# Four graph layers: two aggregations, mixed attention, and four-head masked attention

A Trainium2 kernel in raw Bass, and a series of changes to it. Each change is traced through the code, then its result is given.

The kernel runs four graph layers over 4096 nodes of 128 features as separate instruction streams for SP, PE, ACT, Pool and DVE, ordered by semaphore counts. Layers 0 and 1 go through `NC` = 8 blocks of `CW` = 512 columns: PE aggregates and applies the weights, DVE and ACT finish each block, and Pool computes the inverse roots. Layer 2 goes through `HC` = 16 windows of 256 rows, with `UNITS` = 8 score units per window, a softmax, a mix with the graph columns and a normalisation. Layer 3 first projects queries, keys and values in eight blocks, then handles `STEPS` = 8 tiles (four heads times two) per window. The helper `lagged` gives PE, ACT, Pool and DVE a common pass structure with double-buffered tiles in most phases, and each pass waits for counts that grow by a fixed amount per block or window.

## The inputs

The reference program's inputs, by name, type and shape:

~~~text
x: float32 [4096, 128]
adj: float32 [4096, 4096]
L0_gnn_t: float32 [1]
L0_gnn_alpha: float32 [1]
L0_gnn_W: float32 [128, 128]
L0_gnn_b: float32 [128]
L1_gnn_kernel: float32 [128, 128]
L1_gnn_bias: float32 [128]
L2_gnn_t: float32 []
L2_gnn_alpha: float32 []
L2_gnn_beta: float32 []
L3_gnn_Wq: float32 [128, 128]
L3_gnn_bq: float32 [128]
L3_gnn_Wk: float32 [128, 128]
L3_gnn_bk: float32 [128]
L3_gnn_Wv: float32 [128, 128]
L3_gnn_bv: float32 [128]
L3_gnn_Ws: float32 [128, 128]
L3_gnn_bs: float32 [128]
L3_gnn_Wb: float32 [384, 1]
~~~

## The kernel

This version passes the check below. Parts that the changes do not touch are left out, as marked.

~~~python
from contextlib import ExitStack
import concourse.bass as bass
from concourse import mybir
F32 = mybir.dt.float32
F32R = mybir.dt.float32r
BF16 = mybir.dt.bfloat16
ALU = mybir.AluOpType
ACT = mybir.ActivationFunctionType
AX = mybir.AxisListType
P = 128
N = 4096
D = 128
NT = N // P
CW = 512
NC = N // CW
CT = CW // P
GROUPS = 4
GT = NT // GROUPS
HW = 256
HC = N // HW
HT = HW // P
QW = 1024
NQ = N // QW
HEADS, C = 4, 32
EPS = 1e-5
MASKED = -1.0e30
FLOOR = -1.0e29
def wait(eng, sem, value):
    if isinstance(value, int) and value <= 0:
        return
    eng.wait_ge(sem, value)
def apart(eng, passed):
    eng.sem_inc(passed, 1)
class Chain:
    def __init__(self, eng, sem, per):
        self.eng, self.sem, self.per = eng, sem, per
    def round(self, j):
        self.base, self.k = self.per * j, 0
    def add(self, ins):
        ins.then_inc(self.sem, 1)
        self.k += 1
    def sync(self):
        self.eng.wait_ge(self.sem, self.base + self.k)
    def link(self, ins):
        self.add(ins)
        self.sync()
    def done(self):
        assert self.k == self.per, (self.k, self.per)
def lagged(eng, n, lag, body, first=2):
    for j in range(first):
        body(j, j % 2)
    with eng.Fori(first // 2, n // 2) as t:
        for b in range(2):
            body(2 * t + b, b)
    for j in range(n, n + lag):
        body(j, j % 2)
def inside(j, n):
    return not isinstance(j, int) or 0 <= j < n
def graph_layers(nc, a):
    ctx = ExitStack()
    with ctx:
        def sem(name):
            return ctx.enter_context(nc.semaphore(name))
        def sb(name, shape, dt=F32, at=ctx):
            return at.enter_context(nc.sbuf_tensor(name, shape, dt))
        def ps(name, shape):
            return ctx.enter_context(nc.psum_tensor(name, shape, F32))
# ... lines 68 to 103 left out
        rest_dram = nc.dram_tensor("rest_dram", (2, HC, P, HW), F32, kind="Internal").ap()
        q_dram = nc.dram_tensor("q_dram", (2, HEADS * C, N), F32, kind="Internal").ap()
# ... lines 106 to 160 left out
        qmax3 = sb("qmax3", [P, 2, NQ + 1], F32, l3)
        negmax3 = sb("negmax3", [P, 2], F32, l3)
        den3 = sb("den3", [P, HEADS, 2, HT], F32, l3)
        dsum = sb("dsum", [P, HEADS, HT], F32, l3)
        dinv = sb("dinv", [P, HEADS, HT], F32, l3)
        dots = sb("dots", [P, 5, HT], F32, l3)
        l3.close()
        x_loaded = [sem(f"x_loaded{g}") for g in range(GROUPS)]
        early_in = sem("early_in")
        N_EARLY = 3
        alpha0_in = sem("alpha0_in")
        late_in = sem("late_in")
        N_LATE = 17
        keep_in = sem("keep_in")
        passed_dve, passed_pool, passed_sp = (sem(f"passed_{e}") for e in ("dve", "pool", "sp"))
        setup_dve = sem("setup_dve")
        setup_act = sem("setup_act")
        setup_pool = sem("setup_pool")
        keep_ready = sem("keep_ready")
        cols_in = [sem(f"cols_in{g}") for g in range(GROUPS)]
# ... lines 181 to 249 left out
        PPA, PPD = 5, 7
        PPM = 7
        UNITS = HT * NQ
        LAG2 = UNITS + 3
        STEPS = HEADS * HT
        QUADS = NT // 4
# ... lines 256 to 264 left out
                    n_act += 1
        assert n_act % 2 == 0
        def tile(jj, s):
            return not isinstance(jj, int) or 0 <= STEPS * jj + s < STEPS * HC
        def order(jj, s, q):
            if s < 0:
                jj, s = jj - 1, s + STEPS
            who, k = take[s, q]
            return who, (n_act if who == "act" else n_dve) * jj + k
        def counts(jj, tiles, quads):
            at = {}
            for s in tiles:
                for q in quads:
                    who, n = order(jj, s, q)
                    at[who] = n + 1
            return at
        def projections_over(eng):
            for b in range(2):
                eng.wait_ge(q_saved[b], 16 * NC // 2)
                eng.wait_ge(skip_saved[b], 16 * 2 * NC // 2)
        def one(ap):
            return ap.rearrange("o p n -> (o p) n")
        block = ctx.enter_context(nc.Block())
        @block.sync
        def _(sp):
            def load_early(dst, src):
                sp.dma_start(dst, src).then_inc(early_in, 16)
            def load_late(dst, src):
                sp.dma_start(dst, src).then_inc(late_in, 16)
            def load_cols(j, g):
                src = a_cols[bass.ds(2 * j, 2), :, g * GT:(g + 1) * GT, :].rearrange("h p m n -> p h m n")
                sp.dma_start(cols[g][:, :, :, :], src).then_inc(cols_in[g], 16)
            def load_keep(j):
                m = bass.ds(CW * j, CW)
                sp.dma_start(keep_xt[:, m], a["x_t"][:, m]).then_inc(keep_in, 16)
            sp.dma_start(alpha0, a["alpha0"].partition_broadcast(P)).then_inc(alpha0_in, 16)
            for g in range(GROUPS):
                m = slice(g * GT * D, (g + 1) * GT * D)
                src = a["x"].rearrange("(t p) d -> p t d", p=P)[:, g * GT:(g + 1) * GT, :]
                sp.dma_start(xa[:, m].rearrange("p (t d) -> p t d", d=D), src).then_inc(x_loaded[g], 16)
                load_cols(0, g)
            load_keep(0)
            load_early(ident[:, :], a["ident"])
            load_early(w0[:, :], a["w0_t"])
            load_early(bias0[:, :], a["b0"].partition_broadcast(P))
            for l in range(2):
# ... lines 311 to 319 left out
                    load_late(gate_w[:, :], a["wb"].partition_broadcast(P))
                    for t, name in ((alpha2, "alpha2"), (beta2, "beta2")):
                        load_late(t, a[name].partition_broadcast(P))
                    for g in range(GROUPS):
                        sp.wait_ge(agg_mm[0], GROUPS * (NC - 1) + g + 1)
                        sp.wait_ge(part_done, GROUPS * (NC - 1) + g + 1)
                        load_cols(0, g)
                with sp.Fori(1, NC) as j:
                    if l == 0:
                        sp.wait_ge(keep_ready, j)
                        load_keep(j)
                    for g in range(GROUPS):
                        sp.wait_ge(agg_mm[l], GROUPS * (j - 1) + g + 1)
                        if l == 0:
                            sp.wait_ge(part_done, GROUPS * (j - 1) + g + 1)
                        load_cols(j, g)
            def load_rows2(jj, i):
                src = one(a_rows[bass.ds(HT * jj + i, 1), :, :])
                sp.dma_start(rows2[i][:, :], src).then_inc(rows2_in[i], 16)
            def body2(jj, b):
                for u in range(UNITS):
                    if u == 0 and inside(jj, HC):
                        wait(sp, sc2_out, UNITS * jj)
                        load_rows2(jj, 1)
                    if u == NQ and inside(jj, HC) and not (isinstance(jj, int) and jj == HC - 1):
                        wait(sp, sc2_out, UNITS * jj + NQ)
                        load_rows2(jj + 1, 0)
                    if inside(jj - 1, HC):
# ... lines 348 to 357 left out
            for jj in (HC - 1, HC):
                body2(jj, 0)
            sp.wait_ge(x3_done, HC)
            def load_q(jj, h):
                src = q_dram[:, C * h:C * h + C, bass.ds(HW * jj, HW)]
                for pair_ in range(2):
                    dst = qs[h][2 * C * pair_:2 * C * pair_ + 2 * C, :].bitcast(F32)
                    sp.dma_start(dst, src).then_inc(q_in[h], 16)
            def load_rows3(jj, n):
                i, k = n // NQ, n % NQ
                src = one(a_rows[bass.ds(HT * jj + i, 1), :, QW * k:QW * k + QW])
                sp.dma_start(rows3[k % 2][:, :], src).then_inc(rows3_in[k % 2], 16)
            def load_rest(jj):
                src = rest_dram[:, bass.ds(jj, 1), :, :].rearrange("w o p n -> (o p) w n")
                sp.dma_start(rest_in[:, :, :], src).then_inc(rest_loaded, 16)
# ... lines 373 to 387 left out
            def step3(jj):
                for h, quarters in enumerate(((0, 1, 2, 3), (4, 5), (6, 7), ())):
                    if not (isinstance(jj, int) and jj == HC - 1):
                        for n in quarters:
                            sp.wait_ge(mask_done, HT * NQ * (jj + 1) + n - 1)
                            load_rows3(jj + 1, n)
                        sp.wait_ge(sc3_mm, NQ * (STEPS * jj + HT * (h + 1)))
                        load_q(jj + 1, h)
                    if h == 1 and not (isinstance(jj, int) and jj == 0):
# ... lines 397 to 406 left out
        def _(pe):
            for l in range(2):
                x_in, w = (xa, w0) if l == 0 else (xb, w1)
                def body(j, b, l=l, x_in=x_in, w=w):
                    def aggregate(groups):
                        if not inside(j, NC):
                            return
                        for g in groups:
                            if g == 0:
                                wait(pe, agg_out[l], j - 1)
                            pe.wait_ge(cols_in[g], 16 * (j + 1 + NC * l))
                            if isinstance(j, int) and j == 0:
                                if l == 0:
                                    pe.wait_ge(x_loaded[g], 16)
                                else:
                                    pe.wait_ge(lin_chain[0], CHAIN01[0] * (g + 1) * GT // CT)
                            for m in range(GT):
                                t = g * GT + m
                                mm = pe.matmul(pair[b][:, 0:CW].rearrange("p (h n) -> p h n", h=2),
                                               x_in[:, t * D:(t + 1) * D], cols[g][:, :, m, :],
                                               start=(t == 0), stop=(t == NT - 1))
                            mm.then_inc(agg_mm[l], 1)
                    aggregate((0,))
                    if inside(j - 1, NC):
                        o = 1 - b
                        if isinstance(j, int) and j == 1:
                            if l == 0:
                                pe.wait_ge(early_in, 16 * N_EARLY)
                                pe.wait_ge(setup_pool, 2)
                            else:
                                pe.wait_ge(late_in, 16 * N_LATE)
                        pe.wait_ge(agg_out[l], j)
                        wait(pe, lin_chain[l], CHAIN01[l] * (j - 2))
                        for i in range(CT):
                            mm = pe.matmul(turned[o][:, i * P:(i + 1) * P], agg[o][:, i * P:(i + 1) * P], w[:, :],
                                           start=True, stop=True)
                        if l == 0:
                            pe.wait_ge(part_added, (GROUPS - 1) * j)
                            if inside(j - 2, NC):
                                pe.wait_ge(lin_chain[0], CHAIN01[0] * (j - 2) + 2)
                            for i in range(CT):
                                mm = pe.matmul(sums[:, i:i + 1], part[o][:, 0, i * P:(i + 1) * P], ones[:, :],
                                               start=True, stop=True)
                        mm.then_inc(lin_mm[l], 1)
                    aggregate(range(1, GROUPS))
                    if l == 1 and inside(j - 1, NC):
                        pe.wait_ge(xn_done, CT * j)
                        wait(pe, lo_done, j - 1)
                        for i in range(CT):
                            mm = pe.transpose(turned[2][:, i * P:(i + 1) * P], xn[:, i * P:(i + 1) * P], ident[:, :])
                        mm.then_inc(xn_turn, 1)
                lagged(pe, NC, 1, body)
            def turn(r, slot, v, s):
                wait(pe, mix_done, r - 1)
                for m in range(2):
                    t = 4 * v + 2 * s + m
                    for i in range(HT):
                        mm = pe.transpose(turned[slot][:, m * HW + i * P:m * HW + (i + 1) * P],
                                          prob[turn.b][i][:, t * P:(t + 1) * P], ident[:, :])
                mm.then_inc(turn2, 1)
            def mix_product(r, v, s, b):
                pe.wait_ge(mix_done, r + 1)
                for m in range(2):
                    t = 4 * v + 2 * s + m
                    mm = pe.matmul(mix_sums[b][:, 0:HW], xa[:, t * D:(t + 1) * D], mix[(2 * v + s) % 4][:, m, :],
                                   start=(t == 0), stop=(t == NT - 1))
                mm.then_inc(mix_mm, 1)
            def body2(jj, b):
                for u in range(UNITS):
                    i, k = divmod(u, NQ)
# ... lines 477 to 480 left out
                    def scores(half_):
                        if not inside(jj, HC):
                            return
                        if half_ == 0:
                            if u == 0:
                                pe.wait_ge(st_done, 2 * (jj + 1))
                            wait(pe, sc2_out, tau - 1)
                        m = slice(k * QW + half_ * CW, k * QW + (half_ + 1) * CW)
# ... lines 489 to 493 left out
                        if half_ == 1:
                            mm.then_inc(sc2_mm, 1)
                    turn.b = (b + (u - LAG2) // UNITS) % 2
                    scores(0)
# ... lines 498 to 502 left out
                    if before:
                        if v == 1:
                            wait(pe, fin2, FIN2 * (c - 1))
                        mix_product(r - 2, (v - 1) % UNITS, 0, (turn.b + (v == 0)) % 2)
                    scores(1)
# ... lines 508 to 510 left out
                        mix_product(r - 1, (v - 1) % UNITS, 1, (turn.b + (v == 0)) % 2)
                    if u == 5 and inside(jj - 2, HC):
                        pe.wait_ge(agg2_out, jj - 1)
                        for i2 in range(HT):
                            mm = pe.transpose(mix_sums[b][:, i2 * P:(i2 + 1) * P], agg2[:, i2 * P:(i2 + 1) * P], ident[:, :])
                        mm.then_inc(nat2, 1)
            pe.wait_ge(lo_done, NC)
            pe.wait_ge(hi_done, NC)
            lagged(pe, HC, 2, body2)
            pe.wait_ge(x3_done, HC)
            def project(j, b):
                c = 1 - b
                if inside(j - 1, NC):
                    pe.wait_ge(x3t_done, j)
                    for n, (o, w) in enumerate(((turned[0], wv), (turned[1], ws))):
                        wait(pe, pp_dve, PPD * (j - 2) + n + 1)
                        for i in range(CT):
                            mm = pe.matmul(o[:, i * P:(i + 1) * P], x3t[c][:, i * P:(i + 1) * P], w[:, :],
                                           start=True, stop=True)
                        mm.then_inc(pp_mm, 1)
                if inside(j, NC):
                    pe.wait_ge(x3c_done, j + 1)
                    wait(pe, x3t_done, j)
                    for i in range(CT):
                        mm = pe.transpose(sums[:, i * P:(i + 1) * P], x3c[b][:, i * P:(i + 1) * P], ident[:, :])
                    mm.then_inc(x3_turn, 1)
                if inside(j - 1, NC):
                    wait(pe, pp_dve, PPD * (j - 2) + 3)
                    pe.matmul(turned[2][:, :], wq[:, :], x3t[c][:, :], start=True, stop=True).then_inc(pp_mm, 1)
                    for h in range(HEADS):
                        wait(pe, pp_dve, PPD * (j - 2) + 4 + h)
                        pe.matmul(banks[h], wk[:, h, :, :].rearrange("d a c -> d (a c)"), x3t[c][:, :],
                                  start=True, stop=True).then_inc(pp_mm, 1)
            lagged(pe, NC, 1, project)
            def scores3(jj, h, i, k):
                s = STEPS * jj + HT * h + i
                if k == 0 and i == 0:
                    pe.wait_ge(q_in[h], 32 * (jj + 1))
                wait(pe, sc3_out, NQ * s + k - 1)
                for half_ in range(2):
                    m = slice(k * QW + half_ * CW, k * QW + (half_ + 1) * CW)
                    mm = pe.matmul(pair[k % 2][:, half_ * CW:(half_ + 1) * CW], qs[h][:, i * P:(i + 1) * P],
                                   keys[h][:, m], start=True, stop=True)
                mm.then_inc(sc3_mm, 1)
            def turns3(jj, s, quads):
                sg = STEPS * jj + s
                for q in quads:
                    if q % 4 == 0:
                        pe.wait_ge(exp3, 2 * sg + q // 4 + 1)
                    who, n = order(jj, s, q)
                    if who == "act":
                        slot = take[s % STEPS, q][1] % 2
                        wait(pe, ev_a, n - 1)
                    else:
                        slot = 2
                        wait(pe, ev_d, n)
                    for m in range(4):
                        t = 4 * q + m
                        mm = pe.transpose(turned[slot][:, m * P:(m + 1) * P],
                                          score[s % 2][:, t * P:(t + 1) * P], ident[:, :])
                    mm.then_inc(turn_a if who == "act" else turn_d, 1)
            def values(jj, g, quads):
                h = g % HEADS
                for q in quads:
                    if q == 0:
                        wait(pe, att_done, HT * (HEADS * jj + g))
                    at = counts(jj, (HT * g, HT * g + 1), (q,))
                    if "act" in at:
                        pe.wait_ge(ev_a, at["act"])
                    if "dve" in at:
                        pe.wait_ge(ev_d, at["dve"])
                    for m in range(4):
                        t = 4 * q + m
                        mm = pe.matmul(sums[C * m:C * m + C, 0:HW], xa[:, t * D + C * h:t * D + C * h + C],
                                       probt[:, t, :], start=(q == 0), stop=(q == QUADS - 1))
                    if q == QUADS - 1:
                        mm.then_inc(pv_mm, 1)
            def head_natural(jj, g):
                gg = HEADS * jj + g
                pe.wait_ge(headt_out, gg + 1)
                for i in range(HT):
                    mm = pe.matmul(sums[:, C * i:C * i + C], headt[:, i * P:(i + 1) * P], stack[:, :],
                                   start=True, stop=True)
                mm.then_inc(head_nat, 1)
            def step3(jj, s):
                h, i = divmod(s, HT)
                def scores(k):
                    if tile(jj, s):
                        scores3(jj, h, i, k)
                def turns(lag, quads):
                    if tile(jj, s - lag):
                        turns3(jj, s - lag, quads)
                def products(lag, quads):
                    if tile(jj, HT * (h - lag)):
                        values(jj, h - lag, quads)
# ... lines 606 to 640 left out
        def _(act):
            def body0(j, b):
                act.wait_ge(keep_in, 16 * (j + 1))
                if isinstance(j, int) and j == 0:
                    act.wait_ge(setup_dve, 1)
                m = bass.ds(CW * j, CW)
                act.activation(keep_xt[:, m], keep_xt[:, m], ACT.Copy, scale=keep0).then_inc(keep_ready, 1)
            lagged(act, NC, 0, body0)
            act.wait_ge(late_in, 16 * N_LATE)
            act.activation(sig_e, alpha2, ACT.Exp, scale=-1.0).then_inc(setup_act, 1)
            def body1(j, b):
# ... lines 652 to 661 left out
                if inside(j - 1, NC):
                    act.wait_ge(xn_turn, j)
                    act.copy(xn_hi[:, bass.ds(CW * (j - 1), CW)], turned[2][:, :]).then_inc(hi_done, 1)
            lagged(act, NC, 1, body1)
            def exp_scale(jj, b, i):
                n = HT * jj + i
                act.wait_ge(max2, n + 1)
                act.activation(prob[b][i][:, :], prob[b][i][:, :], ACT.Exp, bias=negmax2[:, i:i + 1],
                               accum_out=den2[:, i:i + 1]).then_inc(exp2, 1)
                act.wait_ge(exp2, n + 1)
                act.wait_ge(nrm_chain, 3 * (n + 1))
                act.activation(prob[b][i][:, :], prob[b][i][:, :], ACT.Copy,
                               scale=nrm2[:, 2, i:i + 1]).then_inc(scaled2, 1)
            def body2(jj, b):
                if inside(jj - 1, HC):
                    exp_scale(jj - 1, 1 - b, 1)
                if inside(jj - 2, HC):
                    act.wait_ge(mix_mm, 2 * UNITS * (jj - 1))
                    wait(act, nat2, jj - 2)
                    act.copy(agg2[:, :], mix_sums[b][:, 0:HW]).then_inc(agg2_out, 1)
                if inside(jj, HC):
                    exp_scale(jj, b, 0)
            lagged(act, HC, 2, body2)
            act.wait_ge(x3_done, HC)
            def project(j, b):
                if inside(j, NC):
                    wait(act, x3_turn, j - 1)
                    act.copy(x3c[b][:, :], xb[:, bass.ds(CW * j, CW)]).then_inc(x3c_done, 1)
                if inside(j, NC):
                    act.wait_ge(x3_turn, j + 1)
                    wait(act, pp_mm, PPM * (j - 1))
                    act.copy(x3t[b][:, :], sums[:, :]).then_inc(x3t_done, 1)
                if inside(j - 1, NC):
                    c = 1 - b
                    wait(act, q_saved[c], 8 * (j - 1 - c))
                    act.wait_ge(pp_mm, PPM * (j - 1) + 3)
                    act.activation(q_out[c][:, 0, :], turned[2][:, :], ACT.Identity, bias=bq[:, :]).then_inc(pp_act, 1)
                    for h in range(HEADS):
                        act.wait_ge(pp_mm, PPM * (j - 1) + 4 + h)
                        act.activation(keys[h][:, bass.ds(CW * (j - 1), CW)], banks[h], ACT.Identity,
                                       bias=bk[:, h:h + 1]).then_inc(pp_act, 1)
            lagged(act, NC, 1, project)
            def exps(jj, s, half_):
                sg = STEPS * jj + s
                h, i = divmod(s % STEPS, HT)
                if half_ == 0:
                    act.wait_ge(max3, sg + 1)
                m = slice(half_ * N // 2, (half_ + 1) * N // 2)
                act.activation(score[s % 2][:, m], score[s % 2][:, m], ACT.Exp, bias=negmax3[:, s % 2:s % 2 + 1],
                               accum_out=den3[:, h, half_, i:i + 1]).then_inc(exp3, 1)
            def out_of_psum(jj, s, quads):
                for q in quads:
                    who, n = order(jj, s, q)
                    if who == "act":
                        act.wait_ge(turn_a, n + 1)
                        i = s % HT
                        act.copy(probt[:, 4 * q:4 * q + 4, i * P:(i + 1) * P],
                                 turned[take[s % STEPS, q][1] % 2][:, :].rearrange("p (m n) -> p m n", m=4))\
                            .then_inc(ev_a, 1)
            def step3(jj, s):
                h, i = divmod(s, HT)
# ... lines 723 to 747 left out
        def _(pool):
            pool.memset(ones[:, :], 1.0).then_inc(setup_pool, 1)
            pool.memset(half[:, :], -0.5).then_inc(setup_pool, 1)
            pool.wait_ge(setup_pool, 2)
            def inverse_root(out, tmp, in_, least, op, n, sem_, count):
                apart(pool, passed_pool)
                pool.tensor_scalar(tmp, in_, least, None, op).then_inc(sem_, 1)
                pool.wait_ge(sem_, count + 1)
                pool.tensor_tensor(out, tmp, half[:, 0:1].to_broadcast([P, n]), ALU.pow).then_inc(sem_, 1)
            for l in range(2):
                def body(j, b, l=l):
                    def add_sums(groups):
                        if l == 0 and inside(j, NC):
                            for g in groups:
                                pool.wait_ge(part_done, GROUPS * j + g + 1)
                                if g > 1:
                                    pool.wait_ge(part_added, (GROUPS - 1) * j + g - 1)
                                pool.tensor_tensor(part[b][:, 0, :], part[b][:, 0, :], part[b][:, g, :], ALU.add)\
                                    .then_inc(part_added, 1)
                    add_sums((1,))
                    if inside(j - 1, NC):
                        pool.wait_ge(lin_chain[l], CHAIN01[l] * j - 4)
                        inverse_root(rstd[:, :], var_e[:, :], mv[:, :, 1], EPS, ALU.add, CT, rstd_pool[l], 2 * (j - 1))
                        if l == 1:
                            pool.wait_ge(sq_done, CT * j)
                            inverse_root(ssq[:, 2, :], ssq[:, 1, :], ssq[:, 0, :], 1e-16, ALU.max, CT, rn_pool, 2 * (j - 1))
                    add_sums((2, 3))
                lagged(pool, NC, 1, body)
                if l == 0:
                    pool.wait_ge(lin_chain[0], CHAIN01[0] * NC)
                    inverse_root(dis[:, :], dis_t[:, :], rowsum[:, :], 1.0, ALU.max, NT, dis_done, 0)
            pool.wait_ge(lo_done, 1)
            pool.wait_ge(hi_done, 1)
            def body2(jj, b):
                if inside(jj, HC):
                    wait(pool, sc2_mm, UNITS * (jj - 1))
                    pool.tensor_copy(st_hi[b][:, :], xn_hi[:, bass.ds(HW * jj, HW)].bitcast(F32)).then_inc(st_done, 1)
                    pool.tensor_copy(st_lo[b][:, :], xn_lo[:, bass.ds(HW * jj, HW)].bitcast(F32)).then_inc(st_done, 1)
                if inside(jj - 3, HC):
                    pool.wait_ge(fin2, FIN2 * (jj - 2))
                    inverse_root(rstd[:, 0:HT], var_e[:, 0:HT], mv[:, 0:HT, 1], EPS, ALU.add, HT, rstd_pool[2], 2 * (jj - 3))
            lagged(pool, HC, 3, body2, first=4)
            def store(j, b):
                pool.wait_ge(pp_dve, PPD * j + 3)
                for c in range(2):
                    dst = one(rest_dram[0, bass.ds(2 * j + c, 1), :, :])
                    pool.dma_start(dst, skip_out[b][:, c * HW:(c + 1) * HW]).then_inc(skip_saved[b], 16)
                pool.dma_start(q_dram[:, :, bass.ds(CW * j, CW)].rearrange("w p n -> p w n"),
                               q_out[b][:, :, :].bitcast(F32)).then_inc(q_saved[b], 16)
            def masks3(jj, b, quarters):
                for n in quarters:
                    i, k = divmod(n, NQ)
                    pool.wait_ge(rows3_in[k % 2], 16 * (HT * NQ // 2 * jj + n // 2 + 1))
                    wait(pool, sc3_out, NQ * (STEPS * (jj - 1) - HT + i) + k + 1)
                    apart(pool, passed_pool)
                    pool.tensor_scalar(masks[b][i][:, k * QW:(k + 1) * QW], rows3[k % 2][:, :], 0.0, MASKED,
                                       ALU.is_equal, ALU.mult).then_inc(mask_done, 1)
            def residual3(jj):
                pool.wait_ge(att_done, HEADS * HT * (jj + 1))
                pool.wait_ge(rest_loaded, 16 * (jj + 1))
                wait(pool, fin3, FIN3 * jj)
                pool.tensor_tensor(diff[:, :], skip_in, att[:, :], ALU.subtract).then_inc(diff_pool, 1)
                pool.tensor_tensor(base[:, :], att[:, :], x3_in, ALU.add).then_inc(diff_pool, 1)
            def finish3(jj):
                pool.wait_ge(fin3, FIN3 * (jj + 1))
                inverse_root(rstd[:, 0:HT], var_e[:, 0:HT], mv[:, 0:HT, 1], EPS, ALU.add, HT, rstd_pool[3], 4 * jj)
                pool.wait_ge(rstd_pool[3], 4 * jj + 2)
                wait(pool, stored, 16 * jj)
                apart(pool, passed_pool)
                for i in range(HT):
                    pool.tensor_scalar(out3[:, i * P:(i + 1) * P], res3[:, i * P:(i + 1) * P], mv[:, i, 0:1],
                                       rstd[:, i:i + 1], ALU.subtract, ALU.mult).then_inc(rstd_pool[3], 1)
                pool.wait_ge(rstd_pool[3], 4 * jj + 4)
                dst = out_v[bass.ds(jj, 1), :, :, :].rearrange("o p i d -> (o p) i d")
                pool.dma_start(dst, out3[:, :].rearrange("p (i d) -> p i d", i=HT)).then_inc(stored, 16)
            def step3(jj, b):
# ... lines 824 to 833 left out
                if not last:
                    masks3(jj + 1, 1 - b, range(6, HT * NQ))
            pool.wait_ge(x3_done, HC)
            for j in range(NC):
                store(j, j % 2)
# ... lines 839 to 841 left out
            step3(0, 0)
            with pool.Fori(0, (HC - 2) // 2) as t:
                step3(2 * t + 1, 1)
                step3(2 * t + 2, 0)
            step3(HC - 1, 1)
            step3(HC, 0)
            pool.wait_ge(stored, 16 * HC)
        @block.vector
        def _(dve):
            dve.wait_ge(alpha0_in, 16)
            dve.tensor_scalar(keep0, alpha0, -1.0, 1.0, ALU.mult, ALU.add).then_inc(setup_dve, 1)
            def setup():
                dve.wait_ge(late_in, 16 * N_LATE)
                dve.tensor_tensor(gate_out[:, :], gate_w[:, 0:D], gate_w[:, 2 * D:3 * D], ALU.add).then_inc(setup_dve, 1)
                dve.tensor_tensor(gate_skip[:, :], gate_w[:, D:2 * D], gate_w[:, 2 * D:3 * D], ALU.subtract).then_inc(setup_dve, 1)
                dve.wait_ge(setup_act, 1)
                dve.tensor_scalar(sig_d, sig_e, 1.0, None, ALU.add).then_inc(setup_dve, 1)
                dve.wait_ge(setup_dve, 4)
                dve.reciprocal(sig2, sig_d).then_inc(setup_dve, 1)
                dve.wait_ge(setup_dve, 5)
                dve.tensor_scalar(negsig2, sig2, -1.0, None, ALU.mult).then_inc(setup_dve, 1)
                dve.wait_ge(setup_dve, 6)
            for l in range(2):
                x_res, x_out = (xa, xb) if l == 0 else (xb, xa)
                chain = Chain(dve, lin_chain[l], CHAIN01[l])
                def body(j, b, l=l, x_res=x_res, x_out=x_out, chain=chain):
                    def row_sums(groups):
                        if l == 0 and inside(j, NC):
                            for g in groups:
                                if g == 0:
                                    wait(dve, lin_mm[0], j - 1)
                                dve.wait_ge(cols_in[g], 16 * (j + 1))
                                dve.tensor_reduce(part[b][:, g, :].rearrange("p (h n) -> p h n", h=2),
                                                  cols[g][:, :, :, :].rearrange("p h m n -> p h n m"),
                                                  AX.X, ALU.add).then_inc(part_done, 1)
                    row_sums(range(2))
                    if inside(j - 1, NC):
# ... lines 879 to 903 left out
                        for i in range(CT):
                            chain.add(dve.bn_aggr(mv[:, i, :], stats[:, i, :]))
                        dve.wait_ge(rstd_pool[l], 2 * j)
                        chain.sync()
                        for i in range(CT):
# ... lines 909 to 943 left out
            def mix_tiles(r, slot, v, s, c):
                dve.wait_ge(turn2, r + 1)
                dve.wait_ge(cols2_in[v % 4], 16 * (UNITS // 4 * c + v // 4 + 1))
                wait(dve, mix_mm, r - 3)
                for m in range(2):
                    t = 4 * v + 2 * s + m
                    ins = dve.scalar_tensor_tensor(mix[(2 * v + s) % 4][:, m, :], cols2[v % 4][:, 2 * s + m, :],
                                                   dis[:, t:t + 1], turned[slot][:, m * HW:(m + 1) * HW],
                                                   ALU.mult, ALU.add)
                ins.then_inc(mix_done, 1)
            def norm2(jj, i):
                n = HT * jj + i
                dve.wait_ge(exp2, n + 1)
                dve.tensor_tensor(nrm2[:, 0, i:i + 1], den2[:, i:i + 1], dis[:, bass.ds(n, 1)], ALU.mult).then_inc(nrm_chain, 1)
                dve.wait_ge(nrm_chain, 3 * n + 1)
                dve.reciprocal(nrm2[:, 1, i:i + 1], nrm2[:, 0, i:i + 1]).then_inc(nrm_chain, 1)
                dve.wait_ge(nrm_chain, 3 * n + 2)
                dve.tensor_tensor(nrm2[:, 2, i:i + 1], nrm2[:, 1, i:i + 1], sig2, ALU.mult).then_inc(nrm_chain, 1)
            def body2(jj, b):
                for u in range(UNITS):
# ... lines 964 to 974 left out
                    if inside(jj, HC):
                        dve.wait_ge(sc2_mm, tau + 1)
                        if k == 0:
                            dve.wait_ge(rows2_in[i], 16 * (jj + 1))
                        wait(dve, turn2, 2 * UNITS * (jj - 2) + 4 * k + 4)
                        apart(dve, passed_dve)
                        m = slice(k * QW, (k + 1) * QW)
                        dve.tensor_tensor_reduce(prob[b][i][:, m], pair[k % 2][:, :], rows2[i][:, m], beta2, -3.0e38,
                                                 ALU.mult, ALU.max, qmax2[:, i, k:k + 1]).then_inc(sc2_out, 1)
                        if k == NQ - 1:
                            dve.wait_ge(sc2_out, tau + 1)
# ... lines 986 to 1005 left out
                    if u == 7 and inside(jj - 2, HC):
                        dve.wait_ge(fin2, FIN2 * (jj - 1))
                        dve.wait_ge(rstd_pool[2], 2 * (jj - 1))
                        for i2 in range(HT):
                            ins = dve.tensor_scalar(xb[:, bass.ds(HW * (jj - 2) + i2 * P, P)],
                                                    res2[:, i2 * P:(i2 + 1) * P], mv[:, i2, 0:1], rstd[:, i2:i2 + 1],
                                                    ALU.subtract, ALU.mult)
                        ins.then_inc(x3_done, 1)
            lagged(dve, HC, 2, body2)
            dve.wait_ge(x3_done, HC)
            def project(j, b):
                wait(dve, skip_saved[b], 16 * (j - b))
                for n, (bias, dst) in enumerate(((bias_v, xa[:, bass.ds(CW * j, CW)]), (bias_s, skip_out[b][:, :]))):
                    dve.wait_ge(pp_mm, PPM * j + 1 + n)
                    shape = dst.rearrange("p (i d) -> p i d", d=D)
                    dve.tensor_tensor(shape, turned[n][:, :].rearrange("p (i d) -> p i d", d=D),
                                      bias[:, :].rearrange("p (o d) -> p o d", o=1).broadcast_to([P, CT, D]), ALU.add)\
                        .then_inc(pp_dve, 1)
                dve.wait_ge(pp_act, PPA * j + 1)
                dve.scalar_tensor_tensor(q_out[b][:, 1, :], turned[2][:, :], bq[:, :],
                                         q_out[b][:, 0, :].bitcast(F32), ALU.add, ALU.subtract).then_inc(pp_dve, 1)
                lo = slice(2 * C, 4 * C)
                for h in range(HEADS):
                    dve.wait_ge(pp_act, PPA * j + 2 + h)
                    kk = keys[h][lo, bass.ds(CW * j, CW)]
                    dve.scalar_tensor_tensor(kk, banks[h][lo, :], bk[lo, h:h + 1], kk.bitcast(F32),
                                             ALU.add, ALU.subtract).then_inc(pp_dve, 1)
# ... lines 1033 to 1035 left out
            fin = Chain(dve, fin3, FIN3)
            att_v = att[:, :].rearrange("p (i c h) -> p i c h", i=HT, h=HEADS)
            def masked(jj, b, s, k):
                h, i = divmod(s, HT)
                sg = STEPS * jj + s
                dve.wait_ge(sc3_mm, NQ * sg + k + 1)
                if h == 0:
                    dve.wait_ge(mask_done, HT * NQ * jj + NQ * i + k + 1)
                if not (isinstance(jj, int) and STEPS * jj + s < 2):
                    at = counts(jj, (s - 2,), (2 * k, 2 * k + 1))
                    if "act" in at:
                        dve.wait_ge(turn_a, at["act"])
                    if "dve" in at:
                        dve.wait_ge(turn_d, at["dve"])
                apart(dve, passed_dve)
                m = slice(k * QW, (k + 1) * QW)
                dve.tensor_tensor_reduce(score[s % 2][:, m], pair[k % 2][:, :], masks[b][i][:, m], float(C) ** -0.5, -3.0e38,
                                         ALU.add, ALU.max, qmax3[:, s % 2, k:k + 1]).then_inc(sc3_out, 1)
            def out_of_psum(jj, s, q):
                if (s % STEPS, q) in take and take[s % STEPS, q][0] == "dve":
                    _, n = order(jj, s, q)
                    i = s % HT
                    dve.wait_ge(turn_d, n + 1)
                    dve.tensor_copy(probt[:, 4 * q:4 * q + 4, i * P:(i + 1) * P],
                                    turned[2][:, :].rearrange("p (m n) -> p m n", m=4)).then_inc(ev_d, 1)
            def step3(jj, b, s):
                h, i = divmod(s, HT)
                live = tile(jj, s)
                def out(lag, q):
                    if isinstance(jj, int) and (jj, s, lag) == (0, 1, 1):
                        projections_over(dve)
                    if tile(jj, s - lag):
                        out_of_psum(jj, s - lag, q)
# ... lines 1069 to 1073 left out
                if group:
                    dve.wait_ge(exp3, 2 * HT * (gg + 1))
                    dve.scalar_tensor_tensor(dsum[:, hd, :], den3[:, hd, 0, :], 1e-30, den3[:, hd, 1, :],
                                             ALU.max, ALU.add).then_inc(dinv_chain, 1)
                if live:
                    masked(jj, b, s, 1)
# ... lines 1080 to 1094 left out
                if live:
                    masked(jj, b, s, 3)
                    dve.wait_ge(sc3_out, NQ * (STEPS * jj + s + 1))
                    dve.tensor_reduce(negmax3[:, s % 2:s % 2 + 1], qmax3[:, s % 2, :], AX.X, ALU.max, negate=True)\
                        .then_inc(max3, 1)
# ... lines 1100 to 1110 left out
                if s == 5 and tile(jj, -1):
# ... lines 1112 to 1115 left out
                    dve.wait_ge(diff_pool, 2 * jj)
                    wait(dve, rstd_pool[3], 4 * (jj - 1))
                    for i2 in range(HT):
                        m = slice(i2 * D, (i2 + 1) * D)
# ... lines 1120 to 1139 left out
_OUT = (N, D)
def kernel(**inputs):
# ... lines 1142 to 1146 left out
    arrays = {
# ... lines 1148 to 1155 left out
        "bq": f["L3_gnn_bq"].reshape(P, 1), "bk": np.tile(f["L3_gnn_bk"].reshape(HEADS, C).T, (4, 1)),
# ... lines 1157 to 1161 left out
        "stack": np.tile(np.eye(C, dtype=np.float32), (4, 1)),
# ... lines 1163 to 1165 left out
    args = {k: nc.dram_tensor(f"in_{k}", v.shape, mybir.dt.from_np(v.dtype), kind="ExternalInput").ap()
            for k, v in arrays.items()}
    args["out"] = nc.dram_tensor("out_x", _OUT, F32, kind="ExternalOutput").ap()
# ... lines 1169 to 1172 left out
~~~

## The check

Each version is built for the chip and then run in the instruction-level simulator with its race detector on. The run must end, and the outputs must be finite and agree with the reference within bounds. A version can fail by a data race (a PSUM bank conflict among them), a semaphore race, a deadlock, NaN or inf, wrong values, a read of memory that it has not written, or a refusal by the build. The simulator fills memory that was never written with NaN and refuses most reads of bytes that still belong to an earlier tile.

## Change 1, to the kernel above

~~~diff
--- before.py
+++ after.py
@@ -46,10 +46,10 @@
         self.sync()
     def done(self):
         assert self.k == self.per, (self.k, self.per)
-def lagged(eng, n, lag, body, first=2):
-    for j in range(first):
-        body(j, j % 2)
-    with eng.Fori(first // 2, n // 2) as t:
+def lagged(eng, n, lag, body):
+    for j in range(2):
+        body(j, j)
+    with eng.Fori(1, n // 2) as t:
         for b in range(2):
             body(2 * t + b, b)
     for j in range(n, n + lag):
@@ -271,13 +271,12 @@
                 jj, s = jj - 1, s + STEPS
             who, k = take[s, q]
             return who, (n_act if who == "act" else n_dve) * jj + k
-        def counts(jj, tiles, quads):
-            at = {}
-            for s in tiles:
-                for q in quads:
-                    who, n = order(jj, s, q)
-                    at[who] = n + 1
-            return at
+        def used(jj, s, q):
+            if s < 0:
+                jj, s = jj - 1, s + STEPS
+            na = max(k for (t, r), (w, k) in take.items() if w == "act" and (t, r) <= (s, q))
+            nd = [k for (t, r), (w, k) in take.items() if w == "dve" and (t, r) <= (s, q)]
+            return n_act * jj + na + 1, n_dve * jj + (max(nd) + 1 if nd else 0)
         def projections_over(eng):
             for b in range(2):
                 eng.wait_ge(q_saved[b], 16 * NC // 2)
@@ -555,8 +554,7 @@
             def turns3(jj, s, quads):
                 sg = STEPS * jj + s
                 for q in quads:
-                    if q % 4 == 0:
-                        pe.wait_ge(exp3, 2 * sg + q // 4 + 1)
+                    pe.wait_ge(exp3, 2 * sg + q // 4 + 1)
                     who, n = order(jj, s, q)
                     if who == "act":
                         slot = take[s % STEPS, q][1] % 2
@@ -574,11 +572,9 @@
                 for q in quads:
                     if q == 0:
                         wait(pe, att_done, HT * (HEADS * jj + g))
-                    at = counts(jj, (HT * g, HT * g + 1), (q,))
-                    if "act" in at:
-                        pe.wait_ge(ev_a, at["act"])
-                    if "dve" in at:
-                        pe.wait_ge(ev_d, at["dve"])
+                    ja, jd = used(jj, HT * g + 1, q)
+                    pe.wait_ge(ev_a, ja)
+                    wait(pe, ev_d, jd)
                     for m in range(4):
                         t = 4 * q + m
                         mm = pe.matmul(sums[C * m:C * m + C, 0:HW], xa[:, t * D + C * h:t * D + C * h + C],
@@ -783,10 +779,10 @@
                     wait(pool, sc2_mm, UNITS * (jj - 1))
                     pool.tensor_copy(st_hi[b][:, :], xn_hi[:, bass.ds(HW * jj, HW)].bitcast(F32)).then_inc(st_done, 1)
                     pool.tensor_copy(st_lo[b][:, :], xn_lo[:, bass.ds(HW * jj, HW)].bitcast(F32)).then_inc(st_done, 1)
-                if inside(jj - 3, HC):
-                    pool.wait_ge(fin2, FIN2 * (jj - 2))
-                    inverse_root(rstd[:, 0:HT], var_e[:, 0:HT], mv[:, 0:HT, 1], EPS, ALU.add, HT, rstd_pool[2], 2 * (jj - 3))
-            lagged(pool, HC, 3, body2, first=4)
+                if inside(jj - 2, HC):
+                    pool.wait_ge(fin2, FIN2 * (jj - 1))
+                    inverse_root(rstd[:, 0:HT], var_e[:, 0:HT], mv[:, 0:HT, 1], EPS, ALU.add, HT, rstd_pool[2], 2 * (jj - 2))
+            lagged(pool, HC, 2, body2)
             def store(j, b):
                 pool.wait_ge(pp_dve, PPD * j + 3)
                 for c in range(2):
@@ -848,7 +844,7 @@
             pool.wait_ge(stored, 16 * HC)
         @block.vector
         def _(dve):
-            dve.wait_ge(alpha0_in, 16)
+            dve.wait_ge(early_in, 16)
             dve.tensor_scalar(keep0, alpha0, -1.0, 1.0, ALU.mult, ALU.add).then_inc(setup_dve, 1)
             def setup():
                 dve.wait_ge(late_in, 16 * N_LATE)
@@ -1042,11 +1038,9 @@
                 if h == 0:
                     dve.wait_ge(mask_done, HT * NQ * jj + NQ * i + k + 1)
                 if not (isinstance(jj, int) and STEPS * jj + s < 2):
-                    at = counts(jj, (s - 2,), (2 * k, 2 * k + 1))
-                    if "act" in at:
-                        dve.wait_ge(turn_a, at["act"])
-                    if "dve" in at:
-                        dve.wait_ge(turn_d, at["dve"])
+                    na, nd = used(jj, s - 2, 2 * k + 1)
+                    wait(dve, turn_a, na)
+                    wait(dve, turn_d, nd)
                 apart(dve, passed_dve)
                 m = slice(k * QW, (k + 1) * QW)
                 dve.tensor_tensor_reduce(score[s % 2][:, m], pair[k % 2][:, :], masks[b][i][:, m], float(C) ** -0.5, -3.0e38,
~~~

The change drops `first` from `lagged`, moves Pool's layer-2 `inverse_root` one window earlier, replaces `counts` with `used`, and makes the `keep0` computation wait on `early_in`. Two things are to be checked: whether `early_in` at 16 means that `alpha0` has landed, and whether the thresholds from `used` cover every turn and copy that `masked` and `values` depend on and can always be reached.

`alpha0` is loaded with `.then_inc(alpha0_in, 16)`. `early_in` is raised by `load_early`, for `ident`, `w0` and `bias0`, 48 in all as `N_EARLY = 3` says. SP issues these three loads one behind another with no wait between them. The Trainium skill, on the page "DMA: Bandwidth & Descriptors", states that a load's 16 arrives in parts from engines that finish independently, and that completion does not follow issue order. DVE's wait for 16 can therefore be met by one load or by parts of several: a semaphore race on `early_in`.

A second fault stands behind it. None of the three loads carries `alpha0`, and the ambiguous wait for 16 proves none of them complete, so the `tensor_scalar` that computes `keep0` reads a tile whose landing that wait does not show. The ambiguous wait precedes that read and is met first.

`used` takes the largest number over all entries at or before a tile and quad. `masked` passes quad `2 * k + 1` and `values` passes tile `HT * g + 1`, so the needed turns and copies are all counted. Those waits come in layer 3, long after DVE's first wait has failed.

Verdict: it fails with a semaphore race.

Result: the version failed with a semaphore race.

~~~text
SemaphoreRace: DVE (I-5175) waits for semaphore $104 early_in >= 16, which can be met by SP (I-62) (incremented it to 16) and also by SP (I-64) (incremented it to 48): on hardware the wait may pass after either.
~~~

## Change 2, to the kernel above

This one passes the check and is taken as given; later changes start from it.

~~~diff
--- before.py
+++ after.py
@@ -46,10 +46,10 @@
         self.sync()
     def done(self):
         assert self.k == self.per, (self.k, self.per)
-def lagged(eng, n, lag, body, first=2):
-    for j in range(first):
-        body(j, j % 2)
-    with eng.Fori(first // 2, n // 2) as t:
+def lagged(eng, n, lag, body):
+    for j in range(2):
+        body(j, j)
+    with eng.Fori(1, n // 2) as t:
         for b in range(2):
             body(2 * t + b, b)
     for j in range(n, n + lag):
@@ -271,13 +271,12 @@
                 jj, s = jj - 1, s + STEPS
             who, k = take[s, q]
             return who, (n_act if who == "act" else n_dve) * jj + k
-        def counts(jj, tiles, quads):
-            at = {}
-            for s in tiles:
-                for q in quads:
-                    who, n = order(jj, s, q)
-                    at[who] = n + 1
-            return at
+        def used(jj, s, q):
+            if s < 0:
+                jj, s = jj - 1, s + STEPS
+            na = max(k for (t, r), (w, k) in take.items() if w == "act" and (t, r) <= (s, q))
+            nd = [k for (t, r), (w, k) in take.items() if w == "dve" and (t, r) <= (s, q)]
+            return n_act * jj + na + 1, n_dve * jj + (max(nd) + 1 if nd else 0)
         def projections_over(eng):
             for b in range(2):
                 eng.wait_ge(q_saved[b], 16 * NC // 2)
@@ -555,8 +554,7 @@
             def turns3(jj, s, quads):
                 sg = STEPS * jj + s
                 for q in quads:
-                    if q % 4 == 0:
-                        pe.wait_ge(exp3, 2 * sg + q // 4 + 1)
+                    pe.wait_ge(exp3, 2 * sg + q // 4 + 1)
                     who, n = order(jj, s, q)
                     if who == "act":
                         slot = take[s % STEPS, q][1] % 2
@@ -574,11 +572,9 @@
                 for q in quads:
                     if q == 0:
                         wait(pe, att_done, HT * (HEADS * jj + g))
-                    at = counts(jj, (HT * g, HT * g + 1), (q,))
-                    if "act" in at:
-                        pe.wait_ge(ev_a, at["act"])
-                    if "dve" in at:
-                        pe.wait_ge(ev_d, at["dve"])
+                    ja, jd = used(jj, HT * g + 1, q)
+                    pe.wait_ge(ev_a, ja)
+                    wait(pe, ev_d, jd)
                     for m in range(4):
                         t = 4 * q + m
                         mm = pe.matmul(sums[C * m:C * m + C, 0:HW], xa[:, t * D + C * h:t * D + C * h + C],
@@ -783,10 +779,10 @@
                     wait(pool, sc2_mm, UNITS * (jj - 1))
                     pool.tensor_copy(st_hi[b][:, :], xn_hi[:, bass.ds(HW * jj, HW)].bitcast(F32)).then_inc(st_done, 1)
                     pool.tensor_copy(st_lo[b][:, :], xn_lo[:, bass.ds(HW * jj, HW)].bitcast(F32)).then_inc(st_done, 1)
-                if inside(jj - 3, HC):
-                    pool.wait_ge(fin2, FIN2 * (jj - 2))
-                    inverse_root(rstd[:, 0:HT], var_e[:, 0:HT], mv[:, 0:HT, 1], EPS, ALU.add, HT, rstd_pool[2], 2 * (jj - 3))
-            lagged(pool, HC, 3, body2, first=4)
+                if inside(jj - 2, HC):
+                    pool.wait_ge(fin2, FIN2 * (jj - 1))
+                    inverse_root(rstd[:, 0:HT], var_e[:, 0:HT], mv[:, 0:HT, 1], EPS, ALU.add, HT, rstd_pool[2], 2 * (jj - 2))
+            lagged(pool, HC, 2, body2)
             def store(j, b):
                 pool.wait_ge(pp_dve, PPD * j + 3)
                 for c in range(2):
@@ -1042,11 +1038,9 @@
                 if h == 0:
                     dve.wait_ge(mask_done, HT * NQ * jj + NQ * i + k + 1)
                 if not (isinstance(jj, int) and STEPS * jj + s < 2):
-                    at = counts(jj, (s - 2,), (2 * k, 2 * k + 1))
-                    if "act" in at:
-                        dve.wait_ge(turn_a, at["act"])
-                    if "dve" in at:
-                        dve.wait_ge(turn_d, at["dve"])
+                    na, nd = used(jj, s - 2, 2 * k + 1)
+                    wait(dve, turn_a, na)
+                    wait(dve, turn_d, nd)
                 apart(dve, passed_dve)
                 m = slice(k * QW, (k + 1) * QW)
                 dve.tensor_tensor_reduce(score[s % 2][:, m], pair[k % 2][:, :], masks[b][i][:, m], float(C) ** -0.5, -3.0e38,
~~~

## Change 3, on top of change 2

~~~diff
--- before.py
+++ after.py
@@ -167,8 +167,7 @@
         l3.close()
         x_loaded = [sem(f"x_loaded{g}") for g in range(GROUPS)]
         early_in = sem("early_in")
-        N_EARLY = 3
-        alpha0_in = sem("alpha0_in")
+        N_EARLY = 4
         late_in = sem("late_in")
         N_LATE = 17
         keep_in = sem("keep_in")
@@ -296,7 +295,7 @@
             def load_keep(j):
                 m = bass.ds(CW * j, CW)
                 sp.dma_start(keep_xt[:, m], a["x_t"][:, m]).then_inc(keep_in, 16)
-            sp.dma_start(alpha0, a["alpha0"].partition_broadcast(P)).then_inc(alpha0_in, 16)
+            load_early(alpha0, a["alpha0"].partition_broadcast(P))
             for g in range(GROUPS):
                 m = slice(g * GT * D, (g + 1) * GT * D)
                 src = a["x"].rearrange("(t p) d -> p t d", p=P)[:, g * GT:(g + 1) * GT, :]
@@ -325,7 +324,6 @@
                         load_cols(0, g)
                 with sp.Fori(1, NC) as j:
                     if l == 0:
-                        sp.wait_ge(keep_ready, j)
                         load_keep(j)
                     for g in range(GROUPS):
                         sp.wait_ge(agg_mm[l], GROUPS * (j - 1) + g + 1)
@@ -844,7 +842,7 @@
             pool.wait_ge(stored, 16 * HC)
         @block.vector
         def _(dve):
-            dve.wait_ge(alpha0_in, 16)
+            dve.wait_ge(early_in, 16)
             dve.tensor_scalar(keep0, alpha0, -1.0, 1.0, ALU.mult, ALU.add).then_inc(setup_dve, 1)
             def setup():
                 dve.wait_ge(late_in, 16 * N_LATE)
~~~

The change moves the `alpha0` load onto `early_in`, raises `N_EARLY` to 4, and removes SP's `keep_ready` wait before `load_keep`. Two things are to be checked: whether `keep_in` at `16 * (j + 1)` means that slice `j` of `keep_xt` has landed, and whether `early_in` at 16 means that `alpha0` has landed when DVE computes `keep0`.

`load_keep(0)` is issued before the loop, and `load_keep(1)` is the first statement of trip 1. Each adds 16 to `keep_in`, and ACT's pass 0 waits for 16. In the version it starts from, `sp.wait_ge(keep_ready, j)` let load 1 go only after ACT had scaled slice 0. Without it both loads may be in flight, and parts of load 1 can complete the 16 while slice 0 is still arriving. The count no longer stands for slice 0, which is one fault.

`early_in` now receives four loads: `alpha0`, then `ident`, `w0` and `bias0`, 64 in all. DVE waits for 16. SP issues the `ident` load without waiting for DVE to pass that wait. The Trainium skill, on "DMA: Bandwidth & Descriptors", says that completion is not first-in first-out for an issuing engine, so `alpha0` being issued first proves nothing. Increments of the `ident` load can fill the 16, and `keep0` is then computed from an `alpha0` that has not landed: a semaphore race.

The `ident` load stands ahead of `load_keep(1)` in SP's stream, so the fault on `early_in` is met before the one on `keep_in`.

Verdict: it fails with a semaphore race.

Result: the version failed with a semaphore race.

~~~text
SemaphoreRace: SP (I-62) increments semaphore 104:early_in from 16 to 32 and is not ordered after DVE (I-5174)'s wait for it >= 16, which can be met by SP (I-52) (incremented it to 16) and also by this update: on hardware the wait may pass after either.
~~~

## Change 4, on top of change 2

~~~diff
--- before.py
+++ after.py
@@ -325,7 +325,6 @@
                         load_cols(0, g)
                 with sp.Fori(1, NC) as j:
                     if l == 0:
-                        sp.wait_ge(keep_ready, j)
                         load_keep(j)
                     for g in range(GROUPS):
                         sp.wait_ge(agg_mm[l], GROUPS * (j - 1) + g + 1)
~~~

The change removes SP's wait on `keep_ready` before each `load_keep(j)`, so these loads are paced only by the waits around `load_cols`. Two things are to be checked: whether the columns of `keep_xt` that `load_keep(j)` writes are free of other accesses when it is issued, and whether `keep_in` at `16 * (j + 1)` means that slice `j` has landed when ACT scales it.

`load_keep(j)` writes columns `CW * j` to `CW * j + 511` of `keep_xt`, and ACT's pass j scales exactly those columns in place. The eight slices are disjoint, and `keep_ready` at j counted the scaling of slices 0 to j - 1, none of which load j writes. Between these loads and ACT's scaling passes there is no overlap of different slices, so the first place is not what breaks.

All eight loads raise the same `keep_in` by 16. `load_keep(0)` is issued ahead of the loop, and trip 1 now opens with `load_keep(1)`, which waits for nothing that ACT does. The later waits on `agg_mm[0]` and `part_done` come too late for load 1. ACT's pass 0 waits for 16. The Trainium skill's page "DMA: Bandwidth & Descriptors" warns that two loads in flight on one semaphore fill each other's counts, because each engine posts its own part.

Load 1's early parts can thus lift `keep_in` to 16 while part of slice 0 is missing: a semaphore race. ACT would scale stale bytes, and the late bytes of load 0 would then remain unscaled.

Verdict: it fails with a semaphore race.

Result: the version failed with a semaphore race.

~~~text
SemaphoreRace: Activation (I-3778) waits for semaphore $107 keep_in >= 16, which can be met by SP (I-61) (incremented it to 16) and also by SP (I-76) (incremented it to 32): on hardware the wait may pass after either.
~~~
